# A change to a kernel

A Trainium2 kernel in raw Bass. Each change is traced through the code before it is run; then its result is given, and at the end why.

## The inputs

From the reference program:

~~~python
kernel_name = 'mk_xattn_seq_d1_seqx_r2_03d48e'
~~~

The reference program's inputs, by name, type and shape:

~~~text
x: float32 [4, 1024, 1024]
ctx_2048: float32 [4, 1601, 1024]
mask_Bx1xSxS2_ff0: float32 [4, 1, 1024, 1601]
L0_xattn_Wq: float32 [1024, 1024]
L0_xattn_bq: float32 [1024]
L0_xattn_Wk: float32 [1024, 256]
L0_xattn_bk: float32 [256]
L0_xattn_Wv: float32 [1024, 256]
L0_xattn_bv: float32 [256]
L0_xattn_Wo: float32 [1024, 1024]
L0_xattn_bo: float32 [1024]
L0_xattn_gamma: float32 [1024]
L0_xattn_beta: float32 [1024]
~~~

## The kernel

This version passes the check below. Parts that the changes do not touch are left out, as marked.

~~~python
from contextlib import ExitStack
import numpy as np
import concourse.bass as bass
from concourse import mybir
F32 = mybir.dt.float32
F32R = mybir.dt.float32r
ALU = mybir.AluOpType
ACT = mybir.ActivationFunctionType
P = 128
B, L, H = 4, 1024, 1024
S = 1601
NH, KVH, HD = 32, 8, 32
G = NH // KVH
KV = KVH * HD
KT = H // P
SCALE = float(HD) ** -0.5
# ... lines 17 to 26 stand in the diff
ST = -(-S // P)
SLAST = S - (ST - 1) * P
STACK = 3 * HD
SHIFT = STACK + 3
OQ = 256
MT = B * L // P
FMAX = 3.0e38
FAR = 1.0e37
SPAD = 1604
HALVES = ((0, 400, 400), (800, 1202, 402))
def xattn_program(nc, x, ctx_kv, mask, wq, bq, wk, bk, wv, bv, wo, bo, gamma, beta, out):
    x_flat = x.rearrange("b l h -> (b l) h")
    ctx_flat = ctx_kv.rearrange("b s h -> (b s) h")
# ... lines 40 to 46 stand in the diff
    r_dram = nc.dram_tensor("reciprocals", [NSTEP, G, LQ], F32, kind="Internal").ap()
    with ExitStack() as whole:
        ident = whole.enter_context(nc.sbuf_tensor("ident", [P, P], F32))
        mask_sum = whole.enter_context(nc.sbuf_tensor("mask_sum", [P, MT], F32))
        project(nc, x_flat, ctx_flat, mask_flat, wq, bq, wk, bk, wv, bv, q_dram, k_dram, v_dram, ident, mask_sum)
# ... lines 52 to 57 stand in the diff
        def sem(name):
            return held.enter_context(nc.semaphore(name))
# ... lines 60 to 114 stand in the diff
        full = [sb(f"full{i}", [P, XC]) for i in range(2)]
# ... lines 116 to 125 stand in the diff
        sum_done = sem("sum_done")
        sum_read = sem("sum_read")
        part_hi = sem("part_hi")
# ... lines 129 to 339 stand in the diff
    NROW = G * LQ // P
    LEAD = 6
    LAG = 2
    POOL = (0, 1, 3, 4, 6, 7, 9, 10)
    REST = tuple(st for st in range(ST) if st not in POOL)
    RINGS = (4, 2)
    SUMS_AT = 2
    PACE = [(1, 1, 0, 1) if st == SUMS_AT or (st - LAG) % ST in REST else (1, 0, 1, 0) for st in range(ST)]
    assert sum(map(sum, PACE)) == 2 * NROW
    MIXED_AT, DENOM_AT = 2, 3
    TURN_AT = 10
    NPOOL = len(POOL) - 1
    QB = 4
    NLT = LQ // P
    NB = L // LQ
    def ring(st):
        return (POOL, RINGS[0], 0) if st in POOL else (REST, RINGS[1], RINGS[0])
    def buffer(s, st):
        tiles, size, first = ring(st)
        return first + (s * len(tiles) + tiles.index(st)) % size
    def tile_before(s, st):
        tiles, size, _ = ring(st)
        n = s * len(tiles) + tiles.index(st) - size
        return n // len(tiles), tiles[n % len(tiles)]
    with ExitStack() as held:
        def sb(name, shape, dt=F32):
            return held.enter_context(nc.sbuf_tensor(name, shape, dt))
        def sem(name):
            return held.enter_context(nc.semaphore(name))
        q_sb = [sb(f"q_sb{i}", [SHIFT, G, LQ], F32R) for i in range(QB)]
        k_sb = [sb(f"k_sb{i}", [SHIFT, SPAD], F32R) for i in range(QB)]
        v_sb = [sb(f"v_sb{i}", [P, ST, HD]) for i in range(QB)]
        mask_max = sb("mask_max", [P, NLT, SPAD])
        mask_exp = sb("mask_exp", [P, NLT, S])
# ... lines 374 to 377 left out
        parts = sb("parts", [P, 3, NROW], F32R)
# ... lines 379 to 386 left out
        score = [held.enter_context(nc.psum_tensor(f"score{i}", [P, 2, 512], F32)) for i in range(2)]
        logit = [held.enter_context(nc.psum_tensor(f"logit{i}", [P, LQ], F32)) for i in range(2)]
        mixed = held.enter_context(nc.psum_tensor("mixed", [P, LQ], F32))
# ... lines 390 to 394 left out
        mask_in = [sem(f"mask_in{i}") for i in range(NLT)]
# ... lines 396 to 406 left out
        turn_done = sem("turn_done2")
# ... lines 408 to 410 left out
        exp_done = sem("exp_done")
# ... lines 412 to 417 left out
        mixed_stored = [sem(f"mixed_stored{i}") for i in range(2)]
        denom_stored = [sem(f"denom_stored{i}") for i in range(2)]
        LOGITS0, MIX0, MAX0 = QB * ST * G, QB * ST, 2 * NROW
        block = held.enter_context(nc.Block())
        @block.sync
        def _(sp):
            sp.wait_ge(flag_done, 1)
            any_mask = sp.value_load(flag[0:1, 0:1], min_val=0, max_val=1)
            def load_step(b, lq, n):
                a, j = b * NB + lq, n % QB
                step = a * KVH + n
                sp.wait_ge(logit_done, step * (ST * G) + ST * G)
                sp.sem_inc(sync_seen, 1)
                for r, part in enumerate((0, 1, 0)):
# ... lines 432 to 438 stand in the diff
                cols = slice(n * HD, (n + 1) * HD)
                sp.dma_start(v_sb[j][:, 0:ST - 1, :], v_dram[bass.ds(b * S, (ST - 1) * P), cols].rearrange("(t p) d -> p t d", p=P)).then_inc(v_in[j], 16)
                sp.dma_start(v_sb[j][0:SLAST, ST - 1, :], v_dram[bass.ds(b * S + (ST - 1) * P, SLAST), cols]).then_inc(v_in[j], 16)
            def load_mask(a, lt):
                sp.wait_ge(max_done, a * (2 * NROW * KVH) + 2 * G * (lt + 1))
                sp.sem_inc(sync_seen, 1)
                sp.dma_start(mask_max[:, lt, 0:S], mask_flat[bass.ds(a * LQ + lt * P, P), :]).then_inc(mask_in[lt], 16)
            def mask_landed(a, lt):
                sp.wait_ge(mask_in[lt], a * 16 + 16)
                sp.sem_inc(mask_ready[lt], KVH // QUAD)
            def load_mask_exp(a):
                with sp.If(any_mask > 0):
                    sp.wait_ge(logit_done, a * (KVH * ST * G) + LOGITS0)
                    sp.sem_inc(sync_seen, 1)
                    for lt in range(NLT):
                        sp.dma_start(mask_exp[:, lt, :], mask_flat[bass.ds(a * LQ + lt * P, P), :]).then_inc(mask_exp_in, 16)
            def shift(step, j):
                sp.wait_ge(turn_copied, step + 1)
                sp.sem_inc(sync_seen, 1)
# ... lines 458 to 460 left out
            def store(step, par):
                sp.wait_ge(mixed_copied, step + 1)
                sp.sem_inc(sync_seen, 1)
                sp.dma_start(a_dram[bass.ds(step, 1)].rearrange("a p l -> (a p) l"), mixed_sb[par][:]).then_inc(mixed_stored[par], 16)
                sp.wait_ge(denom_copied, step + 1)
                sp.sem_inc(sync_seen, 1)
                sp.dma_start(d_dram[bass.ds(step, 1)].rearrange("a h l -> (a h) l"), denom_sb[par][0:P:HD, :]).then_inc(denom_stored[par], 16)
            def batch(b, first=False, last=False):
                for lq in range(NB):
                    for n in range(KVH):
                        a = b * NB + lq
                        step = a * KVH + n
# ... lines 473 to 481 left out
                        final = last and lq == NB - 1
# ... lines 483 to 510 left out
        def _(pool):
# ... lines 512 to 514 left out
            for i, k in enumerate(k_sb):
                pool.wait_ge(const_done, 2 + 2 * i)
                nc.gpsimd.memset(k[0:STACK, S:SPAD].bitcast(F32), 0.0).then_inc(const_done, 1)
                pool.wait_ge(const_done, 3 + 2 * i)
                nc.gpsimd.memset(k[STACK:SHIFT, :].bitcast(F32), 1.0).then_inc(const_done, 1)
            def add(quad, s, n):
                step, st = quad * QUAD + s, POOL[n + 1]
                pool.wait_ge(exp_done, quad * (QUAD * ST * G) + (s * ST + st + 1) * G)
                if n == 0:
                    pool.wait_ge(denom_done, step + 1)
                    first = weights[buffer(s, POOL[0])]
                else:
                    pool.wait_ge(pool_added, step * NPOOL + n)
                    first = sum_pool[s % 2]
                nc.gpsimd.tensor_tensor(sum_pool[s % 2][:], first[:], weights[buffer(s, st)][:], ALU.add).then_inc(pool_added, 1)
            pool.wait_ge(flag_done, 1)
            any_mask = pool.value_load(flag[0:1, 0:1], min_val=0, max_val=1)
            with pool.Fori(0, NLQ) as a:
                with pool.If(any_mask > 0):
                    pool.wait_ge(mask_exp_in, a * (16 * NLT) + 16 * NLT)
                    pool.sem_inc(mask_exp_seen, 1)
                    nc.gpsimd.tensor_scalar(mask_exp[:], mask_exp[:], -FAR, None, ALU.max).then_inc(mask_exp_ready, KVH // QUAD)
                for q in range(KVH // QUAD):
                    for s in range(QUAD):
                        for n in range(NPOOL):
                            add(a * (KVH // QUAD) + q, s, n)
        @block.tensor
        def _(pe):
            pe.sem_inc(logit_done, LOGITS0)
            pe.sem_inc(mix_done, MIX0)
            pe.sem_inc(denom_done, 2)
            pe.wait_ge(const_done, 2 + 2 * QB)
            pe.wait_ge(count_done, 1)
            nc.tensor.matmul(denom[0:1, 0:1], count[:], ones[:, 0:1], start=True, stop=True).then_inc(total_done, 1)
            def scores(quad, m, j):
                buf, k = m // NROW % QB, m % NROW
                lt, h = k // G, k % G
                if k == 0 and j == 0:
                    pe.wait_ge(qk_in[buf], quad * 96 + 96 * (m // (NROW * QUAD) + 1))
                if not (isinstance(quad, int) and quad * QUAD * NROW + m == 0):
                    pe.wait_ge(max_done, quad * (2 * QUAD * NROW) + (2 * m + j - 1 + MAX0))
                s0, s1, w = HALVES[j]
                for c, start in enumerate((s0, s1)):
                    last = nc.tensor.matmul(score[j][:, c, 0:w], q_sb[buf][0:STACK, h, lt * P:(lt + 1) * P], k_sb[buf][0:STACK, start:start + w], start=True, stop=True)
                last.then_inc(score_done, 1)
            def turn(quad, s):
# ... lines 561 to 567 stand in the diff
                n = (s * ST + st) * G + h
                if st == 0 and h == 0:
                    pe.wait_ge(shift_in[s], quad * 48 + 48)
                    if masked:
                        pe.wait_ge(mask_exp_ready, quad + 1)
                if not (isinstance(quad, int) and quad == 0 and n < 2):
                    pe.wait_ge(exp_done, quad * (QUAD * ST * G) + (n - 1))
                if st == TURN_AT + 1 and h == 0:
                    step = quad * QUAD + s
                    pe.wait_ge(turn_copied, NSTEP if isinstance(step, int) and step == NSTEP - 1 else step + 2)
                w = min(P, S - st * P)
                keys = slice(st * P, st * P + w)
                bank = logit[h % 2]
                if masked:
                    for lt in range(NLT):
                        nc.tensor.matmul(bank[0:w, lt * P:(lt + 1) * P], mask_exp[:, lt, keys], ident[:], start=(lt == 0), stop=False, skip_group_check=True)
                nc.tensor.matmul(bank[0:w, :], k_sb[s][:, keys], q_sb[s][:, h, :], start=not masked, stop=True, skip_group_check=masked).then_inc(logit_done, 1)
            def sum_heads(out, lhs, rhs, w, start, stop, a=0, b=LQ):
                for h in range(G):
                    last = nc.tensor.matmul(out[h * HD:(h + 1) * HD, a:b], lhs, rhs[0:w, h, a:b], start=start, stop=stop, skip_group_check=b - a < LQ)
                return last
            def mix(quad, tile, a=0, b=LQ):
                s, st = tile // ST % QUAD, tile % ST
                if a == 0:
                    if st == 0:
                        pe.wait_ge(v_in[s], quad * 32 + 32)
                        if not (isinstance(quad, int) and quad * QUAD + s == 0):
                            pe.wait_ge(mixed_copied, quad * QUAD + s)
                    pe.wait_ge(exp_done, quad * (QUAD * ST * G) + (tile + 1) * G)
                w = min(P, S - st * P)
                last = sum_heads(mixed, v_sb[s][0:w, st, :], weights[buffer(s, st)], w, st == 0 and a == 0, st == ST - 1, a, b)
                if b == LQ:
                    last.then_inc(mix_done, 1)
            def total(quad, tile):
# ... lines 602 to 604 left out
                pe.wait_ge(exp_done, quad * (QUAD * ST * G) + (tile + 1) * G)
                w = min(P, S - st * P)
                sum_heads(denom, ones[0:w, :], weights[buffer(s, st)], w, st == REST[0], False)
            def denominators(step, par):
                pe.wait_ge(pool_added, step * NPOOL + NPOOL)
                sum_heads(denom, ones[:], sum_pool[par], P, False, True).then_inc(denom_done, 1)
# ... lines 611 to 656 left out
        def _(dve):
# ... lines 658 to 662 left out
            def maxima(quad, m, j):
# ... lines 664 to 672 left out
                s0, _, w = HALVES[j]
                half, whole = half_max[:, m % 2:m % 2 + 1], row_max[m // NROW % 2][:, h, lt:lt + 1]
# ... lines 675 to 708 left out
        def _(act):
# ... lines 710 to 712 left out
            def exponents(quad, s, st, h):
                n = (s * ST + st) * G + h
                before, old = tile_before(s, st)
# ... lines 716 to 754 left out
def output(nc, x_flat, wo, bo, gamma, beta, a_dram, d_dram, r_dram, out_flat):
    NT = OQ // P
    NOB = B * L // OQ
    with ExitStack() as held:
        def sb(name, shape, dt=F32):
            return held.enter_context(nc.sbuf_tensor(name, shape, dt))
        def sem(name):
            return held.enter_context(nc.semaphore(name))
# ... lines 763 to 776 left out
        acc = [held.enter_context(nc.psum_tensor(f"acc{i}", [P, 2, 512], F32)) for i in range(NT)]
        w_in, rows_in = sem("wo_in"), sem("rows_const_in")
        w_hi_done, w_lo_done = sem("wo_hi_done"), sem("wo_lo_done")
# ... lines 780 to 793 left out
        final = sem("final")
        stored = sem("out_stored")
        free = [sem(f"total_free{i}") for i in range(NT)]
        block = held.enter_context(nc.Block())
        @block.sync
        def _(sp):
            sp.dma_start(dens[:], d_dram.rearrange("a h l -> (a h l)").rearrange("(p n) -> p n", p=P)).then_inc(dens_in, 16)
            sp.dma_start(wo_raw[:], wo.rearrange("(t p) n -> p t n", p=P)).then_inc(w_in, 16)
            for row, src in ((bo_row, bo), (gamma_row, gamma), (beta_row, beta)):
                sp.dma_start(row[:], src.partition_broadcast(P)).then_inc(rows_in, 16)
            sp.wait_ge(dens_recip, 1)
            sp.dma_start(r_dram.rearrange("a h l -> (a h l)").rearrange("(p n) -> p n", p=P), dens[:]).then_inc(dens_out, 16)
            sp.wait_ge(dens_out, 16)
            def load_block(i, j):
                sp.wait_ge(a_lo_done, i * 2 + (j + 1))
                cols = slice(j * OQ, (j + 1) * OQ)
                sp.dma_start(a_in[j][:], a_dram[bass.ds(i * KVH, KVH), :, cols].rearrange("k p l -> p k l")).then_inc(a_landed[j], 16)
                for h in range(G):
                    sp.dma_start(r_in[j][h * HD:(h + 1) * HD], r_dram[bass.ds(i * KVH, KVH), h, cols].partition_broadcast(HD)).then_inc(a_landed[j], 16)
            def load_x(i, j):
                for t in range(NT):
                    sp.wait_ge(total_done, i * (2 * NT) + (j * NT + t + 1))
                    sp.dma_start(resid[t][:], x_flat[bass.ds(i * (2 * OQ) + (j * OQ + t * P), P), :]).then_inc(x_landed[t], 16)
            for j in range(2):
                load_block(0, j)
            with sp.Fori(0, NOB // 2 - 1) as i:
                for j in range(2):
                    load_x(i, j)
                    load_block(i + 1, j)
            for j in range(2):
                load_x(NOB // 2 - 1, j)
        @block.tensor
        def _(pe):
            pe.sem_inc(proj_done, 2 * NT)
            pe.wait_ge(w_lo_done, KVH)
            with pe.Fori(0, NOB // 2) as i:
                for j in range(2):
                    pe.wait_ge(a_lo_done, i * 2 + (j + 3))
                    for t in range(NT):
                        pe.wait_ge(total_done, i * (2 * NT) + (j * NT + t + 1))
                        cols = slice(t * P, (t + 1) * P)
                        for n in range(2):
                            out_cols = slice(n * 512, (n + 1) * 512)
                            terms = [(a, w, k) for a, w in ((a_hi[j], wo_hi), (a_lo[j], wo_hi), (a_hi[j], wo_lo)) for k in range(KVH)]
                            for m, (a, w, k) in enumerate(terms):
                                last = nc.tensor.matmul(acc[t][:, n, :], a[:, k, cols], w[:, k, out_cols], start=(m == 0), stop=(m == len(terms) - 1))
                        last.then_inc(proj_done, 1)
        @block.scalar
        def _(act):
            act.wait_ge(w_in, 16)
            for k in range(KVH):
                nc.scalar.copy(wo_hi[:, k, :], wo_raw[:, k, :]).then_inc(w_hi_done, 1)
            act.wait_ge(eps_done, 1)
            def split_hi(pair, j):
                act.wait_ge(normed_done, pair * 2 + (j + 1))
                act.wait_ge(proj_done, (pair * 2 + j) * NT + NT)
                nc.scalar.copy(a_hi[j][:], a_in[j][:]).then_inc(a_hi_done, 1)
            def deviations(pair, j):
                for t in range(NT):
                    act.wait_ge(chain, ((pair * 2 + j) * NT + (t + 1)) * 3)
                    nc.scalar.activation(spread[t][:, 0:1], moments[t][:, 1:2], ACT.Sqrt, bias=eps[:]).then_inc(std_done, 1)
            split_hi(0, 0)
            with act.Fori(0, NOB // 2 - 1) as i:
                split_hi(i, 1)
                deviations(i, 0)
                split_hi(i + 1, 0)
                deviations(i, 1)
            split_hi(NOB // 2 - 1, 1)
            deviations(NOB // 2 - 1, 0)
            deviations(NOB // 2 - 1, 1)
# ... lines 864 to 875 left out
            def split_lo(i, j):
                dve.wait_ge(a_hi_done, i * 2 + (j + 1))
                nc.vector.tensor_tensor(a_lo[j][:], a_in[j][:], a_hi[j][:].bitcast(F32), ALU.subtract).then_inc(a_lo_done, 1)
# ... lines 879 to 911 left out
        def _(pool):
            nc.gpsimd.memset(eps[:], EPS).then_inc(eps_done, 1)
            for t in range(NT):
                pool.sem_inc(free[t], 1)
            pool.wait_ge(rows_in, 48)
            def add_bias(i, j, t):
                pool.wait_ge(x_landed[t], i * 32 + (j * 16 + 16))
                nc.gpsimd.tensor_tensor(resid[t][:], resid[t][:], bo_row[:], ALU.add).then_inc(resid_done, 1)
            with pool.Fori(0, NOB // 2) as i:
                for j in range(2):
                    for t in range(NT):
                        add_bias(i, j, t)
                    for t in range(NT):
                        n = i * (2 * NT) + (j * NT + t)
                        pool.wait_ge(scaled, n * 2 + 2)
                        nc.gpsimd.tensor_tensor(total[t][:], total[t][:], beta_row[:], ALU.add).then_inc(final, 1)
                        pool.wait_ge(final, n + 1)
                        pool.dma_start(out_flat[bass.ds(i * (2 * OQ) + (j * OQ + t * P), P), :], total[t][:]).then_inc(stored, 16)
                        pool.wait_ge(stored, n * 16 + 16)
                        pool.sem_inc(free[t], 1)
# ... lines 932 to 945 left out
~~~

## The check

Each version is built for the chip and then run in the instruction-level simulator with its race detector on. The run must end, and the outputs must be finite and agree with the reference within bounds. A version can fail by a data race, a semaphore race, a deadlock, NaN or inf, wrong values, a read of memory that it has not written, or a refusal by the build. The simulator fills memory that was never written with NaN and refuses most reads of bytes that still belong to an earlier tile.

## Change 1, to the kernel above

~~~diff
--- before.py
+++ after.py
@@ -17,10 +17,7 @@
 EPS = 1e-6
 XC = 512
 NXC = B * L // XC
-CC = 402
-CSTART = (0, 400, 800, S - CC)
-NCC = len(CSTART)
-VSUB = (0, 128, 256, CC - P)
+NCC = -(-B * S // XC)
 LQ = 512
 NLQ = B * L // LQ
 NSTEP = NLQ * KVH
@@ -40,7 +37,7 @@
     mask_flat = mask.rearrange("b o l s -> (b o l) s")
     out_flat = out.rearrange("b l h -> (b l) h")
     q_dram = nc.dram_tensor("q_parts", [NLQ, KVH, 2, P, LQ], F32, kind="Internal").ap()
-    k_dram = nc.dram_tensor("k_parts", [B, 2, KV, S], F32, kind="Internal").ap()
+    k_dram = nc.dram_tensor("k_parts", [2, KV, B * S], F32, kind="Internal").ap()
     v_dram = nc.dram_tensor("v_rows", [B * S, KV], F32, kind="Internal").ap()
     a_dram = nc.dram_tensor("weighted", [NSTEP, P, LQ], F32, kind="Internal").ap()
     d_dram = nc.dram_tensor("denominators", [NSTEP, G, LQ], F32, kind="Internal").ap()
@@ -52,6 +49,34 @@
         attend(nc, mask_flat, q_dram, k_dram, v_dram, a_dram, d_dram, ident, mask_sum)
         output(nc, x_flat, wo, bo, gamma, beta, a_dram, d_dram, r_dram, out_flat)
 def project(nc, x_flat, ctx_flat, mask_flat, wq, bq, wk, bk, wv, bv, q_dram, k_dram, v_dram, ident, mask_sum):
+    XG, KG = KT, KV // P
+    CG = KG + XC // P
+    BESIDE = {"x": [(t,) for t in range(KT)], "ctx": [(0, 1), (2, 3), (4,), (5,), (6,), (7,)]}
+    HALF = H // 2
+    MPC = MT // NXC
+    def chunk(kind, c):
+        return c if kind == "ctx" else c + NCC
+    def sums(kind, c):
+        return c * CG if kind == "ctx" else c * XG + NCC * CG
+    def parts(kind, c):
+        return c * KG if kind == "ctx" else c * XG + NCC * KG
+    def start(c):
+        return B * S - XC if isinstance(c, int) and c == NCC - 1 else c * XC
+    def bank(kind, par, g):
+        return ((par * CG if kind == "ctx" else NCC * CG) + g) % 4
+    def final(kind, c):
+        return kind == "x" and isinstance(c, int) and c == NXC - 1
+    def all_chunks(engine, step):
+        with engine.Fori(0, NCC // 2 - 1) as i:
+            for par in range(2):
+                step("ctx", i * 2 + par, par)
+        for c in range(NCC - 3, NCC):
+            step("ctx", c, c % 2)
+        with engine.Fori(0, NXC // 2 - 1) as i:
+            for par in range(2):
+                step("x", i * 2 + par, (par + NCC) % 2)
+        for c in range(NXC - 2, NXC):
+            step("x", c, (c + NCC) % 2)
     with ExitStack() as held:
         def sb(name, shape, dt=F32):
             return held.enter_context(nc.sbuf_tensor(name, shape, dt))
@@ -60,55 +85,9 @@
         wq_hi, wq_lo = sb("wq_hi", [P, KT, H], F32R), sb("wq_lo", [P, KT, H], F32R)
         wk_hi, wk_lo = sb("wk_hi", [P, KT, KV], F32R), sb("wk_lo", [P, KT, KV], F32R)
         wv_hi, wv_lo = sb("wv_hi", [P, KT, KV], F32R), sb("wv_lo", [P, KT, KV], F32R)
-        bq_col, bk_col = sb("bq_col", [P, KT]), sb("bk_col", [P, KV // P])
+        bq_col, bk_col = sb("bq_col", [P, KT]), sb("bk_col", [P, KG])
         bq_scaled = sb("bq_scaled", [P, KT])
         bv_row = sb("bv_row", [P, KV])
-        with ExitStack() as staging:
-            w_raw = staging.enter_context(nc.sbuf_tensor("w_raw", [P, KT, H], F32))
-            kv_raw = staging.enter_context(nc.sbuf_tensor("kv_raw", [P, 2, KT, KV], F32))
-            wq_in, wk_in, wv_in, bias_in = (staging.enter_context(nc.semaphore(n)) for n in ("wq_in", "wk_in", "wv_in", "bias_in"))
-            w_hi_done, w_lo_done = (staging.enter_context(nc.semaphore(n)) for n in ("w_hi_done", "w_lo_done"))
-            ident_zero, ident_done = (staging.enter_context(nc.semaphore(n)) for n in ("ident_zero", "ident_done"))
-            parts = (
-                (wq_in, w_raw[:], wq_hi, wq_lo),
-                (wk_in, kv_raw[:, 0], wk_hi, wk_lo),
-                (wv_in, kv_raw[:, 1], wv_hi, wv_lo),
-            )
-            block = staging.enter_context(nc.Block())
-            @block.sync
-            def _(sp):
-                sp.dma_start(w_raw[:], wq.rearrange("(t p) n -> p t n", p=P)).then_inc(wq_in, 16)
-                sp.dma_start(kv_raw[:, 0], wk.rearrange("(t p) n -> p t n", p=P)).then_inc(wk_in, 16)
-                sp.dma_start(kv_raw[:, 1], wv.rearrange("(t p) n -> p t n", p=P)).then_inc(wv_in, 16)
-                with nc.allow_non_contiguous_dma(reason="biases by column"):
-                    sp.dma_start(bq_col[:], bq.rearrange("(c p) -> p c", p=P)).then_inc(bias_in, 16)
-                    sp.dma_start(bk_col[:], bk.rearrange("(c p) -> p c", p=P)).then_inc(bias_in, 16)
-                sp.dma_start(bv_row[:], bv.partition_broadcast(P)).then_inc(bias_in, 16)
-            @block.scalar
-            def _(act):
-                for raw_in, raw, hi, _ in parts:
-                    act.wait_ge(raw_in, 16)
-                    for t in range(KT):
-                        nc.scalar.copy(hi[:, t, :], raw[:, t, :]).then_inc(w_hi_done, 1)
-            @block.vector
-            def _(dve):
-                n = 0
-                for _, raw, hi, lo in parts:
-                    for t in range(KT):
-                        n += 1
-                        dve.wait_ge(w_hi_done, n)
-                        nc.vector.tensor_tensor(lo[:, t, :], raw[:, t, :], hi[:, t, :].bitcast(F32), ALU.subtract).then_inc(w_lo_done, 1)
-                dve.wait_ge(bias_in, 48)
-                nc.vector.tensor_scalar(bq_scaled[:], bq_col[:], SCALE, None, ALU.mult).then_inc(w_lo_done, 1)
-                dve.wait_ge(w_lo_done, 3 * KT + 1)
-            @block.gpsimd
-            def _(pool):
-                nc.gpsimd.memset(ident[:], 0.0).then_inc(ident_zero, 1)
-                pool.wait_ge(ident_zero, 1)
-                nc.gpsimd.affine_select(out=ident[:], in_=ident[:], compare_op=ALU.not_equal, fill=1.0, base=0,
-                                        pattern=[[-1, P]], channel_multiplier=1).then_inc(ident_done, 1)
-                pool.wait_ge(ident_done, 1)
-        MPC = MT // (B * NCC)
         rows = sb("rows", [P, XC // P, H])
         t_hi = [sb(f"t_hi{i}", [P, KT, XC], F32R) for i in range(2)]
         t_lo = [sb(f"t_lo{i}", [P, KT, XC], F32R) for i in range(2)]
@@ -116,10 +95,21 @@
         o_hi = [sb(f"o_hi{i}", [P, XC], F32R) for i in range(2)]
         o_lo = [sb(f"o_lo{i}", [P, XC], F32R) for i in range(2)]
         v_out = [sb(f"v_out{i}", [P, KV]) for i in range(2)]
-        mask_tile = [sb(f"mask_tile{i}", [P, S]) for i in range(MPC)]
+        landing = sb("landing", [P, 2 * S])
+        LAND = 2 * S // H
         turned = [held.enter_context(nc.psum_tensor(f"turned{i}", [P, XC], F32)) for i in range(2)]
         summed = [held.enter_context(nc.psum_tensor(f"summed{i}", [P, XC], F32)) for i in range(4)]
-        rows_in = sem("rows_in")
+        w_pieces = [(w.rearrange("(t p) n -> p t n", p=P)[:, t:t + n], hi[:, t:t + n, :], lo[:, t:t + n, :])
+                    for w, hi, lo, n in ((wk, wk_hi, wk_lo, H // KV), (wv, wv_hi, wv_lo, H // KV), (wq, wq_hi, wq_lo, 1))
+                    for t in range(0, KT, n)]
+        KVW = 2 * KT * KV // H
+        W_RUNS = (range(KVW), range(KVW, KVW + 3), range(KVW + 3, KVW + 6), range(KVW + 6, len(w_pieces)))
+        w_in = [sem(f"w_in{i}") for i in range(LAND)]
+        w_hi_done, w_lo_done = sem("w_hi_done"), sem("w_lo_done")
+        bias_in = sem("bias_in")
+        bias_done = sem("bias_done")
+        ident_zero, ident_done = sem("ident_zero"), sem("ident_done")
+        rows_in = [sem(f"rows_in{i}") for i in range(2)]
         turn_done = sem("turn_done")
         hi_done = sem("hi_done")
         lo_done = sem("lo_done")
@@ -129,211 +119,213 @@
         part_lo = sem("part_lo")
         part_stored = sem("part_stored")
         v_stored = sem("v_stored")
-        mask_in = sem("mask_tile_in")
+        mask_in = [sem(f"mask_tile_in{i}") for i in range(2)]
         mask_summed = sem("mask_summed")
         mask_seen = sem("mask_seen")
         part_free = [sem(f"part_free{i}") for i in range(2)]
         v_free = [sem(f"v_free{i}") for i in range(2)]
-        XG, CG = KT, KV // P + len(VSUB)
-        NX_SLICE, NX_SUM, NX_PART = NXC * KT, NXC * XG, NXC * XG // 2
-        def slices(kind, c):
-            return c * KT if kind == "x" else c * KT + NX_SLICE
-        def sums(kind, c):
-            return c * XG if kind == "x" else c * CG + NX_SUM
-        def landed(kind, c):
-            return c * 16 + 16 if kind == "x" else c * 32 + (16 * NXC + 32)
-        def width(kind):
-            return XC if kind == "x" else CC
         block = held.enter_context(nc.Block())
         @block.sync
         def _(sp):
-            def load_x(c):
-                sp.dma_start(rows[:], x_flat[bass.ds(c * XC, XC), :].rearrange("(t p) h -> p t h", p=P)).then_inc(rows_in, 16)
-            load_x(0)
-            with sp.Fori(1, NXC) as c:
-                sp.wait_ge(turn_done, c * KT)
-                load_x(c)
-            with sp.Fori(0, B) as b:
-                for n, start in enumerate(CSTART):
-                    sp.wait_ge(turn_done, b * (NCC * KT) + (NX_SLICE + n * KT))
-                    sp.dma_start(rows[:, 0:3, :], ctx_flat[bass.ds(b * S + start, 3 * P), :].rearrange("(t p) h -> p t h", p=P)).then_inc(rows_in, 16)
-                    sp.dma_start(rows[0:CC - 3 * P, 3, :], ctx_flat[bass.ds(b * S + (start + 3 * P), CC - 3 * P), :]).then_inc(rows_in, 16)
+            def load(kind, c, half):
+                u = chunk(kind, c)
+                if not (isinstance(u, int) and u == 0):
+                    sp.wait_ge(turn_done, u * KT + (half - 1) * KT // 2)
+                src, first = (ctx_flat, start(c)) if kind == "ctx" else (x_flat, c * XC)
+                cols = slice(half * HALF, (half + 1) * HALF)
+                sp.dma_start(rows[:, :, cols], src[bass.ds(first, XC), cols].rearrange("(t p) h -> p t h", p=P)).then_inc(rows_in[half], 16)
+            def load_mask(c, j):
+                tile = c * MPC + j
+                sp.wait_ge(mask_summed, tile + 1)
+                sp.dma_start(landing[:, j % 2 * S:(j % 2 + 1) * S], mask_flat[bass.ds(tile * P, P), :]).then_inc(mask_in[j % 2], 16)
+            def step(kind, c, par):
+                following = ("x", 0) if isinstance(c, int) and (kind, c) == ("ctx", NCC - 1) else (kind, c + 1)
+                for half in range(2):
+                    if kind == "x":
+                        for j in ((0, 1, 2), (3,))[half]:
+                            load_mask(c, j)
+                    if not final(kind, c):
+                        load(*following, half)
+            for half in range(2):
+                load("ctx", 0, half)
+            with nc.allow_non_contiguous_dma(reason="biases by column"):
+                sp.dma_start(bq_col[:], bq.rearrange("(c p) -> p c", p=P)).then_inc(bias_in, 16)
+                sp.dma_start(bk_col[:], bk.rearrange("(c p) -> p c", p=P)).then_inc(bias_in, 16)
+            sp.dma_start(bv_row[:], bv.partition_broadcast(P)).then_inc(bias_in, 16)
+            all_chunks(sp, step)
         @block.tensor
         def _(pe):
-            pe.sem_inc(sum_done, 2 * XG)
-            def turn(kind, c):
-                n0 = slices(kind, c)
-                pe.wait_ge(rows_in, landed(kind, c))
-                for t in range(KT):
-                    pe.wait_ge(lo_done, n0 + (t + 1))
-                    for at in range(0, width(kind), P):
-                        w = min(P, width(kind) - at)
-                        last = nc.tensor.transpose(turned[t % 2][:, at:at + w], rows[0:w, at // P, t * P:(t + 1) * P], ident[0:w, 0:w])
-                    last.then_inc(turn_done, 1)
+            pe.sem_inc(sum_done, 1)
+            pe.wait_ge(ident_done, 1)
+            def turn(u, t):
+                if t % (KT // 2) == 0:
+                    pe.wait_ge(rows_in[t // (KT // 2)], u * 16 + 16)
+                pe.wait_ge(lo_done, u * KT + (t + 1))
+                for a in range(XC // P):
+                    last = nc.tensor.transpose(turned[t % 2][:, a * P:(a + 1) * P], rows[:, a, t * P:(t + 1) * P], ident[:])
+                last.then_inc(turn_done, 1)
             def three(acc, pairs):
-                n = 0
-                for lhs, rhs in pairs:
+                for n, (lhs, rhs) in enumerate(pairs):
                     last = nc.tensor.matmul(acc, lhs, rhs, start=(n == 0), stop=(n == len(pairs) - 1))
-                    n += 1
                 last.then_inc(sum_done, 1)
-            def multiply(kind, c, par):
-                n0, g = sums(kind, c), 0
-                off = 0 if kind == "x" else par * CG
-                pe.wait_ge(lo_done, slices(kind, c) + (KT + 2))
+            def step(kind, c, par):
+                u = chunk(kind, c)
                 hi, lo = t_hi[par], t_lo[par]
-                w_hi, w_lo, tiles = (wq_hi, wq_lo, KT) if kind == "x" else (wk_hi, wk_lo, KV // P)
-                for ct in range(tiles):
-                    pe.wait_ge(sum_read, n0 + (g + 1))
-                    cols = slice(ct * P, (ct + 1) * P)
-                    three(summed[(off + g) % 4][:, 0:width(kind)],
-                          [(w[:, t, cols], m[:, t, 0:width(kind)]) for w, m in ((w_hi, hi), (w_hi, lo), (w_lo, hi)) for t in range(KT)])
-                    g += 1
-                if kind == "ctx":
-                    for v0 in VSUB:
-                        pe.wait_ge(sum_read, n0 + (g + 1))
-                        three(summed[(off + g) % 4][:, 0:KV],
-                              [(m[:, t, v0:v0 + P], w[:, t, :]) for m, w in ((hi, wv_hi), (lo, wv_hi), (hi, wv_lo)) for t in range(KT)])
-                        g += 1
-            turn("x", 0)
+                for g, beside in enumerate(BESIDE[kind]):
+                    if not final(kind, c):
+                        for t in beside:
+                            turn(u + 1, t)
+                    if g == 0:
+                        pe.wait_ge(lo_done, u * KT + (KT + 2))
+                    pe.wait_ge(sum_read, sums(kind, c) + (g + 1))
+                    acc = summed[bank(kind, par, g)]
+                    if kind == "x" or g < KG:
+                        w_hi, w_lo = (wq_hi, wq_lo) if kind == "x" else (wk_hi, wk_lo)
+                        cols = slice(g * P, (g + 1) * P)
+                        three(acc[:], [(w[:, t, cols], m[:, t, :]) for w, m in ((w_hi, hi), (w_hi, lo), (w_lo, hi)) for t in range(KT)])
+                    else:
+                        cols = slice((g - KG) * P, (g - KG + 1) * P)
+                        three(acc[:, 0:KV], [(m[:, t, cols], w[:, t, :]) for m, w in ((hi, wv_hi), (lo, wv_hi), (hi, wv_lo)) for t in range(KT)])
+            for t in range(KT):
+                turn(0, t)
+            pe.wait_ge(w_lo_done, KVW)
+            with pe.Fori(0, NCC // 2 - 1) as i:
+                for par in range(2):
+                    step("ctx", i * 2 + par, par)
+            for c in range(NCC - 3, NCC):
+                step("ctx", c, c % 2)
+            pe.wait_ge(w_lo_done, KVW + KT)
             with pe.Fori(0, NXC // 2 - 1) as i:
                 for par in range(2):
-                    turn("x", i * 2 + (par + 1))
-                    multiply("x", i * 2 + par, par)
-            turn("x", NXC - 1)
-            multiply("x", NXC - 2, 0)
-            turn("ctx", 0)
-            multiply("x", NXC - 1, 1)
-            with pe.Fori(0, B * NCC // 2 - 1) as i:
-                for par in range(2):
-                    turn("ctx", i * 2 + (par + 1))
-                    multiply("ctx", i * 2 + par, par)
-            turn("ctx", B * NCC - 1)
-            multiply("ctx", B * NCC - 2, 0)
-            multiply("ctx", B * NCC - 1, 1)
+                    step("x", i * 2 + par, (par + NCC) % 2)
+            for c in range(NXC - 2, NXC):
+                step("x", c, (c + NCC) % 2)
         @block.scalar
         def _(act):
-            def split_hi(kind, c, par):
-                n0 = slices(kind, c)
-                before = c * XG + XG if kind == "x" else (c + 9) * XG if isinstance(c, int) and c < 2 else c * CG + (NX_SUM + 2 * XG - CG)
-                act.wait_ge(sum_done, before)
-                for t in range(KT):
-                    act.wait_ge(turn_done, n0 + (t + 1))
-                    nc.scalar.copy(t_hi[par][:, t, 0:width(kind)], turned[t % 2][:, 0:width(kind)]).then_inc(hi_done, 1)
-            def parts_hi(kind, c, par):
-                n0 = sums(kind, c) + 2 * XG
-                off = 0 if kind == "x" else par * CG
-                if kind == "ctx":
-                    if not (isinstance(c, int) and c == 0):
-                        act.wait_ge(mask_summed, c * MPC)
-                    for j in range(MPC):
-                        act.dma_start(mask_tile[j][:], mask_flat[bass.ds(c * (MPC * P) + j * P, P), :]).then_inc(mask_in, 16)
-                for g in range(KT if kind == "x" else KV // P):
-                    act.wait_ge(sum_done, n0 + (g + 1))
-                    seq = c * (XG // 2) + g // 2 if kind == "x" else c + NX_PART
-                    act.wait_ge(part_free[g % 2], seq + 1)
-                    acc = summed[(off + g) % 4][:, 0:width(kind)]
-                    if kind == "x":
-                        ins = nc.scalar.activation(o_hi[g % 2][:, 0:XC], acc, ACT.Identity, bias=bq_scaled[:, g:g + 1], scale=SCALE)
-                    else:
-                        ins = nc.scalar.activation(o_hi[g % 2][:, 0:CC], acc, ACT.Identity, bias=bk_col[:, g:g + 1])
-                    ins.then_inc(part_hi, 1)
-            split_hi("x", 0, 0)
-            with act.Fori(0, NXC // 2 - 1) as i:
-                for par in range(2):
-                    split_hi("x", i * 2 + (par + 1), 1 - par)
-                    parts_hi("x", i * 2 + par, par)
-            split_hi("x", NXC - 1, 1)
-            parts_hi("x", NXC - 2, 0)
-            split_hi("ctx", 0, 0)
-            parts_hi("x", NXC - 1, 1)
-            split_hi("ctx", 1, 1)
-            parts_hi("ctx", 0, 0)
-            with act.Fori(0, B * NCC // 2 - 1) as i:
-                split_hi("ctx", i * 2 + 2, 0)
-                parts_hi("ctx", i * 2 + 1, 1)
-                split_hi("ctx", i * 2 + 3, 1)
-                parts_hi("ctx", i * 2 + 2, 0)
-            parts_hi("ctx", B * NCC - 1, 1)
+            def landed(n):
+                hi = w_pieces[n][1]
+                return landing[:, n % LAND * H:(n % LAND + 1) * H].rearrange("p (t n) -> p t n", t=hi.shape[1])
+            def load_weights(pieces):
+                for n in pieces:
+                    if n >= LAND:
+                        act.wait_ge(w_lo_done, n - LAND + 1)
+                    act.dma_start(landed(n), w_pieces[n][0]).then_inc(w_in[n % LAND], 16)
+            def split_weights_hi(pieces):
+                for n in pieces:
+                    act.wait_ge(w_in[n % LAND], n // LAND * 16 + 16)
+                    nc.scalar.copy(w_pieces[n][1], landed(n)).then_inc(w_hi_done, 1)
+            load_weights(range(LAND))
+            def split_hi(u, t, par):
+                act.wait_ge(turn_done, u * KT + (t + 1))
+                nc.scalar.copy(t_hi[par][:, t, :], turned[t % 2][:]).then_inc(hi_done, 1)
+            def step(kind, c, par):
+                u, n0 = chunk(kind, c), sums(kind, c)
+                act.wait_ge(sum_done, n0 + 1)
+                for g, beside in enumerate(BESIDE[kind]):
+                    if not final(kind, c):
+                        for t in beside:
+                            split_hi(u + 1, t, 1 - par)
+                    if kind == "ctx" and isinstance(c, int) and g == 2:
+                        split_weights_hi(W_RUNS[c - NCC + 4])
+                    if kind == "x" or g < KG:
+                        act.wait_ge(sum_done, n0 + (g + 2))
+                        act.wait_ge(part_free[g % 2], c + 1 if kind == "ctx" else c * (XG // 2) + (NCC + g // 2 + 1))
+                        acc = summed[bank(kind, par, g)][:]
+                        if kind == "x":
+                            ins = nc.scalar.activation(o_hi[g % 2][:], acc, ACT.Identity, bias=bq_scaled[:, g:g + 1], scale=SCALE)
+                        else:
+                            ins = nc.scalar.activation(o_hi[g % 2][:], acc, ACT.Identity, bias=bk_col[:, g:g + 1])
+                        ins.then_inc(part_hi, 1)
+                if kind == "ctx" and isinstance(c, int) and c < NCC - 1:
+                    load_weights(W_RUNS[c - NCC + 5])
+            for t in range(KT):
+                split_hi(0, t, 0)
+            load_weights(range(LAND, KVW))
+            split_weights_hi(W_RUNS[0])
+            load_weights(W_RUNS[1])
+            act.wait_ge(bias_in, 48)
+            act.wait_ge(bias_done, 1)
+            all_chunks(act, step)
         @block.vector
         def _(dve):
             dve.sem_inc(lo_done, 2)
             dve.sem_inc(sum_read, 4)
-            def split_lo(kind, c, par):
-                n0 = slices(kind, c)
-                for t in range(KT):
-                    dve.wait_ge(hi_done, n0 + (t + 1))
-                    w = width(kind)
-                    nc.vector.tensor_tensor(t_lo[par][:, t, 0:w], turned[t % 2][:, 0:w], t_hi[par][:, t, 0:w].bitcast(F32), ALU.subtract).then_inc(lo_done, 1)
-            def parts_lo(kind, c, par):
-                n0 = sums(kind, c)
-                p0 = c * XG if kind == "x" else c * (KV // P) + NXC * XG
-                off = 0 if kind == "x" else par * CG
-                w, tiles = (XC, KT) if kind == "x" else (CC, KV // P)
-                for g in range(tiles):
-                    dve.wait_ge(part_hi, p0 + (g + 1))
-                    acc = summed[(off + g) % 4][:, 0:w]
-                    if kind == "x":
-                        ins = nc.vector.tensor_scalar(full[g % 2][:, 0:w], acc, SCALE, bq_scaled[:, g:g + 1], ALU.mult, ALU.add)
+            dve.sem_inc(mask_summed, 2)
+            def split_lo(u, t, par):
+                dve.wait_ge(hi_done, u * KT + (t + 1))
+                nc.vector.tensor_tensor(t_lo[par][:, t, :], turned[t % 2][:], t_hi[par][:, t, :].bitcast(F32), ALU.subtract).then_inc(lo_done, 1)
+            def split_weights_lo(pieces):
+                for n in pieces:
+                    _, hi, lo = w_pieces[n]
+                    dve.wait_ge(w_hi_done, n + 1)
+                    raw = landing[:, n % LAND * H:(n % LAND + 1) * H].rearrange("p (t n) -> p t n", t=hi.shape[1])
+                    nc.vector.tensor_tensor(lo, raw, hi.bitcast(F32), ALU.subtract).then_inc(w_lo_done, 1)
+            def sum_mask(c, j):
+                dve.wait_ge(mask_in[j % 2], c * (8 * MPC) + (j // 2 + 1) * 16)
+                dve.sem_inc(mask_seen, 1)
+                nc.vector.tensor_reduce(mask_sum[:, bass.ds(c * MPC + j, 1)], landing[:, j % 2 * S:(j % 2 + 1) * S], mybir.AxisListType.X, ALU.add,
+                                        apply_absolute_value=True).then_inc(mask_summed, 1)
+            def step(kind, c, par):
+                u, n0 = chunk(kind, c), sums(kind, c)
+                for g, beside in enumerate(BESIDE[kind]):
+                    if not final(kind, c):
+                        for t in beside:
+                            split_lo(u + 1, t, 1 - par)
+                    if kind == "ctx" and isinstance(c, int) and g == 2:
+                        split_weights_lo(W_RUNS[c - NCC + 4])
+                    acc = summed[bank(kind, par, g)]
+                    if kind == "x" or g < KG:
+                        dve.wait_ge(part_hi, parts(kind, c) + (g + 1))
+                        if kind == "x":
+                            ins = nc.vector.tensor_scalar(full[g % 2][:], acc[:], SCALE, bq_scaled[:, g:g + 1], ALU.mult, ALU.add)
+                        else:
+                            ins = nc.vector.tensor_scalar(full[g % 2][:], acc[:], bk_col[:, g:g + 1], None, ALU.add)
+                        ins.then_inc(sum_read, 1)
+                        dve.wait_ge(sum_read, n0 + (g + 5))
+                        nc.vector.tensor_tensor(o_lo[g % 2][:], full[g % 2][:], o_hi[g % 2][:].bitcast(F32), ALU.subtract).then_inc(part_lo, 1)
                     else:
-                        ins = nc.vector.tensor_scalar(full[g % 2][:, 0:w], acc, bk_col[:, g:g + 1], None, ALU.add)
-                    ins.then_inc(sum_read, 1)
-                    dve.wait_ge(sum_read, n0 + (g + 5))
-                    nc.vector.tensor_tensor(o_lo[g % 2][:, 0:w], full[g % 2][:, 0:w], o_hi[g % 2][:, 0:w].bitcast(F32), ALU.subtract).then_inc(part_lo, 1)
-                if kind == "ctx":
-                    for j in range(len(VSUB)):
-                        g = tiles + j
-                        dve.wait_ge(sum_done, n0 + (g + 1 + 2 * XG))
-                        dve.wait_ge(v_free[j % 2], c * 2 + (j // 2 + 1))
-                        nc.vector.tensor_tensor(v_out[j % 2][:], summed[(off + g) % 4][:, 0:KV], bv_row[:], ALU.add).then_inc(sum_read, 1)
-                    dve.wait_ge(mask_in, c * (16 * MPC) + 16 * MPC)
-                    dve.sem_inc(mask_seen, MPC)
-                    for j in range(MPC):
-                        nc.vector.tensor_reduce(mask_sum[:, bass.ds(c * MPC + j, 1)], mask_tile[j][:], mybir.AxisListType.X, ALU.add, apply_absolute_value=True).then_inc(mask_summed, 1)
-            split_lo("x", 0, 0)
-            with dve.Fori(0, NXC // 2 - 1) as i:
-                for par in range(2):
-                    split_lo("x", i * 2 + (par + 1), 1 - par)
-                    parts_lo("x", i * 2 + par, par)
-            split_lo("x", NXC - 1, 1)
-            parts_lo("x", NXC - 2, 0)
-            split_lo("ctx", 0, 0)
-            parts_lo("x", NXC - 1, 1)
-            with dve.Fori(0, B * NCC // 2 - 1) as i:
-                for par in range(2):
-                    split_lo("ctx", i * 2 + (par + 1), 1 - par)
-                    parts_lo("ctx", i * 2 + par, par)
-            split_lo("ctx", B * NCC - 1, 1)
-            parts_lo("ctx", B * NCC - 2, 0)
-            parts_lo("ctx", B * NCC - 1, 1)
-            dve.wait_ge(mask_summed, MT)
+                        j = g - KG
+                        dve.wait_ge(sum_done, n0 + (g + 2))
+                        dve.wait_ge(v_free[j % 2], c * (XC // P // 2) + (j // 2 + 1))
+                        nc.vector.tensor_tensor(v_out[j % 2][:], acc[:, 0:KV], bv_row[:], ALU.add).then_inc(sum_read, 1)
+                    if kind == "x" and g % 2:
+                        sum_mask(c, g // 2)
+            for t in range(KT):
+                split_lo(0, t, 0)
+            split_weights_lo(W_RUNS[0])
+            dve.wait_ge(bias_in, 48)
+            nc.vector.tensor_scalar(bq_scaled[:], bq_col[:], SCALE, None, ALU.mult).then_inc(bias_done, 1)
+            dve.wait_ge(bias_done, 1)
+            all_chunks(dve, step)
+            dve.wait_ge(mask_summed, 2 + MT)
         @block.gpsimd
         def _(pool):
+            nc.gpsimd.memset(ident[:], 0.0).then_inc(ident_zero, 1)
+            pool.wait_ge(ident_zero, 1)
+            nc.gpsimd.affine_select(out=ident[:], in_=ident[:], compare_op=ALU.not_equal, fill=1.0, base=0,
+                                    pattern=[[-1, P]], channel_multiplier=1).then_inc(ident_done, 1)
             for i in range(2):
                 pool.sem_inc(part_free[i], 1)
                 pool.sem_inc(v_free[i], 1)
-            with pool.Fori(0, NXC) as c:
-                for g in range(KT):
-                    pool.wait_ge(part_lo, c * XG + (g + 1))
+            def step(kind, c, par):
+                p0 = parts(kind, c)
+                for g in range(XG if kind == "x" else KG):
+                    pool.wait_ge(part_lo, p0 + (g + 1))
                     for n, part in enumerate((o_hi, o_lo)):
-                        dst = q_dram[bass.ds(c, 1), g, n].rearrange("a p l -> (a p) l")
+                        if kind == "x":
+                            dst = q_dram[bass.ds(c, 1), g, n].rearrange("a p l -> (a p) l")
+                        else:
+                            dst = k_dram[n, g * P:(g + 1) * P, bass.ds(start(c), XC)]
                         pool.dma_start(dst, part[g % 2][:].bitcast(F32)).then_inc(part_stored, 16)
-                    pool.wait_ge(part_stored, c * (32 * XG) + 32 * (g + 1))
+                    pool.wait_ge(part_stored, p0 * 32 + 32 * (g + 1))
                     pool.sem_inc(part_free[g % 2], 1)
-            with pool.Fori(0, B) as b:
-                for n, start in enumerate(CSTART):
-                    for g in range(KV // P):
-                        seq = NXC * XG + n * (KV // P) + g + 1
-                        pool.wait_ge(part_lo, b * (NCC * KV // P) + seq)
-                        for m, part in enumerate((o_hi, o_lo)):
-                            dst = k_dram[bass.ds(b, 1), m, g * P:(g + 1) * P, start:start + CC].rearrange("b p s -> (b p) s")
-                            pool.dma_start(dst, part[g % 2][:, 0:CC].bitcast(F32)).then_inc(part_stored, 16)
-                        pool.wait_ge(part_stored, b * (32 * NCC * KV // P) + 32 * seq)
-                        pool.sem_inc(part_free[g % 2], 1)
-                    for j, v0 in enumerate(VSUB):
-                        pool.wait_ge(sum_read, b * (NCC * CG) + (NX_SUM + n * CG + KV // P + j + 1 + 4))
-                        pool.dma_start(v_dram[bass.ds(b * S + (start + v0), P), :], v_out[j % 2][:]).then_inc(v_stored, 16)
-                        pool.wait_ge(v_stored, b * (16 * NCC * len(VSUB)) + 16 * (n * len(VSUB) + j + 1))
+                if kind == "ctx":
+                    for j in range(XC // P):
+                        pool.wait_ge(sum_read, sums(kind, c) + (KG + j + 1 + 4))
+                        pool.dma_start(v_dram[bass.ds(start(c) + j * P, P), :], v_out[j % 2][:]).then_inc(v_stored, 16)
+                        pool.wait_ge(v_stored, c * (16 * XC // P) + 16 * (j + 1))
                         pool.sem_inc(v_free[j % 2], 1)
+            all_chunks(pool, step)
 def attend(nc, mask_flat, q_dram, k_dram, v_dram, a_dram, d_dram, ident, mask_sum):
     QUAD = 4
     NQUAD = NSTEP // QUAD
@@ -432,7 +424,7 @@
                     src = q_dram[bass.ds(a, 1), n, part].rearrange("a (h d) l -> (a d) h l", d=HD)
                     sp.dma_start(q_sb[j][r * HD:(r + 1) * HD].bitcast(F32), src).then_inc(qk_in[j], 16)
                 for r, part in enumerate((0, 0, 1)):
-                    src = k_dram[bass.ds(b, 1), part, n * HD:(n + 1) * HD, :].rearrange("b d s -> (b d) s")
+                    src = k_dram[part, n * HD:(n + 1) * HD, bass.ds(b * S, S)]
                     sp.dma_start(k_sb[j][r * HD:(r + 1) * HD, 0:S].bitcast(F32), src).then_inc(qk_in[j], 16)
                 sp.wait_ge(mix_done, step * ST + ST)
                 sp.sem_inc(sync_seen, 1)
@@ -561,7 +553,7 @@
                 step = quad * QUAD + s
                 pe.wait_ge(rest_done, step * 4 + 4)
                 if not (isinstance(step, int) and step == 0):
-                    pe.wait_ge(exp_done, quad * (QUAD * ST * G) + ((s - 1) * ST + TURN_AT + 1) * G)
+                    pe.wait_ge(exp_done, quad * (QUAD * ST * G) + (((s - 1) * ST + TURN_AT) * G + 3))
                 pe.sem_inc(parts_seen, 1)
                 nc.tensor.transpose(logit[0][0:3 * NROW, 0:P], parts[:].bitcast(F32).rearrange("p a r -> p (a r)"), ident[:]).then_inc(turn_done, 1)
             def logits(quad, s, st, h, masked):
~~~

### Trace

1. The hunks, in order.
 - Constants: `CC`, `CSTART` and `VSUB` go; `NCC = -(-B * S // XC)` = ceil(6404/512) = 13.
 - `k_dram` becomes `[2, KV, B*S]`.
 - `project` gains helper functions (`chunk`, `sums`, `parts`, `start`, `bank`, `all_chunks`). Order is now ctx chunks 0..12, then x chunks 0..7.
 - The weight staging block goes. Weights now land in pieces in `landing` [128, 3202], shared with the mask tiles. New semaphores are `w_in[3]` and `bias_done`; `w_hi_done`, `w_lo_done`, `bias_in` and `ident_*` move out of the staging block, and `rows_in` and `mask_in` become lists of two.
 - All five engine programs of `project` are rewritten around `step`.
 - `attend`: the k load reads the new layout, and the wait before the transpose in `turn` is one less.

2. Constants. XG = 8, KG = 2, CG = 2+4 = 6, MPC = 32//8 = 4. `sums`: ctx 6c, x 8c+78. `parts`: ctx 2c, x 8c+26. `chunk`: ctx c, x c+13. The ctx Fori runs 5 trips (c 0..9), then 10, 11, 12; the x Fori runs 3 trips (c 0..5), then 6, 7. Parity is u % 2 throughout, since x passes `(c + NCC) % 2`. Banks: 6c mod 4 is 0 or 2, equal to par*6 mod 4; x starts at 78 mod 4 = 2. The four-bank rotation is continuous. Closes.

3. Does the last ctx chunk overrun? `start(12)` = 6404-512 = 5892, so it covers 5892..6403. It rewrites 5892..6143, which chunk 11 also wrote. The pool waits `part_stored` to p0*32+32(g+1) after each pair and `v_stored` after each v store, so the second write follows the landed first one, with the same values. Closes.

4. Rows. `load(kind, c, half)` waits `turn_done` at u*8-4 for half 0 and u*8 for half 1. For u = 1 that is 4 and 8: half 0 is columns 0..511, read by turns t = 0..3 of chunk 0. Matmul-type instructions complete in program order (the Trainium skill, TensorE page), so the counts mean what they say. `rows_in[half]` rises 16 per chunk and PE waits u*16+16; one load is in flight per semaphore. Closes.

5. Start of PE. `turn(0, t)` waits `ident_done` 1, `rows_in` 16 and `lo_done` t+1. With `dve.sem_inc(lo_done, 2)`, turns 0 and 1 start free and turn 2 needs `lo_done` 3, meaning `split_lo(0,0)` done. ACT `split_hi(0,t,0)` waits `turn_done` t+1; DVE waits `hi_done` t+1. The eight tiles of chunk 0 run through. PE then stands at `pe.wait_ge(w_lo_done, KVW)`.

6. Weight pieces. `w_pieces` holds wk with n = H//KV = 4, t = 0, 4 (2 pieces), wv likewise (2), and wq with n = 1 (8): 12 in all. `LAND = 2 * S // H` = 3202//1024 = 3. `KVW = 2 * KT * KV // H` = 4096//1024 = 4. So `W_RUNS` = 0..3, 4..6, 7..9, 10..11. Each piece is 1024 fp32 per partition, in slot n % 3.

7. Can ACT get through its first lines? Its program order is:
 - `load_weights(range(LAND))`: pieces 0, 1, 2; `n >= LAND` is false, so there is no wait.
 - eight `split_hi(0, t, 0)`, which complete by step 5.
 - `load_weights(range(LAND, KVW))` = `range(3, 4)`, piece 3. Here 3 >= 3, so `act.wait_ge(w_lo_done, n - LAND + 1)` is a wait for `w_lo_done` >= 1.
 - only afterwards `split_weights_hi(W_RUNS[0])`, whose first copy does `.then_inc(w_hi_done, 1)`.
 Who raises `w_lo_done` to 1? Its only increment is in DVE `split_weights_lo`, on piece 0, after `dve.wait_ge(w_hi_done, n + 1)` = 1. Who raises `w_hi_done`? Only the ACT copy in `split_weights_hi`, which stands after ACT's wait.

8. Could anything break that ring? There is no `sem_inc` on `w_lo_done` or `w_hi_done` in the PE, DVE, pool or sync programs of `project`; the initial increments cover `sum_done`, `lo_done`, `sum_read`, `mask_summed`, `part_free` and `v_free`. The semaphores of those names in `output` belong to a different scope, entered after `project`. ACT's wait sits in its own instruction stream ahead of the copies; waits block that stream in order. If KVW had been at most 3, the range would be empty; it is 4. Thus ACT waits on DVE, DVE on ACT, PE on `w_lo_done` >= 4, and the pool on `part_lo` >= 1. Sync stops at `load("ctx", 2, 0)`, which needs `turn_done` 12 while PE stays at 8. The cycle holds on every schedule.

9. Remaining places, briefly. Mask tiles share `landing` with pieces 10 and 11. Sync's `load_mask(0, 0)` waits `mask_summed` >= 1, already met by the initial 2, and follows only `turn_done` >= 104, i.e. the turns of chunk 12, made during step ctx 11. Pieces 10 and 11 (columns 1024..3071) are loaded at the end of ACT's step 11 and split in step 12. Tile 0 covers columns 0..1600, so it overlaps piece 10. DVE's later splits do not order it: `turn(12,7)` implies only `split_lo(12,5)`. That is a data race in text, but it lies far beyond the stuck point.

10. `attend`. The k source `k_dram[part, n*32:(n+1)*32, ds(b*S, S)]` matches what the pool writes, `k_dram[n, g*P:(g+1)*P, ds(start(c), XC)]`. The turn wait drops from (TURN_AT+1)*G to TURN_AT*G+3: `logit[0]` serves h = 0 and 2, and the third exponent of that tile is h = 2, so the bank has been read. Closes.

11. Space. `landing` at 12808 bytes replaces two mask tiles of 6404 bytes each (old MPC = 32//16 = 2). The staging buffers were scoped and released. No growth that matters.

12. Weighing. The landing race of step 9 needs execution past ctx chunk 11, which is never reached. The wait for `w_lo_done` >= 1 ahead of the only copies that can lead to it is met first and on every schedule, after chunk 0 has been transposed. The forecast is a deadlock in the first phase, with ACT at the load of weight piece 3.

Verdict before the run: it deadlocks (chance of passing: 2 in 100).

### Result

The version deadlocked.

~~~text
DeadlockException: Deadlock detected!
simulate(): machine quiescent with 10 timeline(s) still parked — deadlock:
  Core 0: DVE waits for ACT, ACT waits for DVE.
  The program has branches, so an instruction said to be still to come may never run.
  Core 0: DVE is stuck at I-2938 (TensorTensor, kernel.py:262): w_hi_done (Sem103) is 0 and must be >= 1. ACT I-2436 (TensorCopy, kernel.py:216) would add 1, but comes 1 instruction after I-2434, where ACT is stuck; 11 more instructions would add to it.
  Core 0: ACT is stuck at I-2434 (DMACopy, kernel.py:212): w_lo_done (Sem104) is 0 and must be >= 1. DVE I-2938 (TensorTensor, kernel.py:262) would add 1, but DVE is stuck at it; 11 more instructions would add to it.
  Core 0: SP is stuck at I-23738 (FusedRegOps, just before kernel.py:136): turn_done (Sem111) is 8 and must be >= 12. PE I-344 (Matmult, kernel.py:165) would add 1, but comes 7 instructions after I-323, where PE is stuck; 63 more instructions would add to it.
  Core 0: PL is stuck at I-23801 (FusedRegOps, just before kernel.py:319): part_lo (Sem117) is 0 and must be >= 1. DVE I-2978 (TensorTensor, kernel.py:285) would add 1, but comes 14 instructions after I-2938,
~~~

## Trying a fix

Step 7 found it: ACT's I-2434 loads piece 3, awaiting `w_lo_done` 1, ahead of copy I-2436 that DVE's I-2938 needs. Copies 0 to 2 must precede it. Sync repeats the slip: `load_mask(c, 2)` precedes rows its awaited sum needs. Step 9's overlap needs a wait.

~~~diff
--- before.py
+++ after.py
@@ -142,9 +142,11 @@
                 following = ("x", 0) if isinstance(c, int) and (kind, c) == ("ctx", NCC - 1) else (kind, c + 1)
                 for half in range(2):
+                    if not final(kind, c):
+                        load(*following, half)
                     if kind == "x":
                         for j in ((0, 1, 2), (3,))[half]:
                             load_mask(c, j)
-                    if not final(kind, c):
-                        load(*following, half)
+                if kind == "ctx" and isinstance(c, int) and c == NCC - 1:
+                    sp.wait_ge(w_lo_done, len(w_pieces))
             for half in range(2):
                 load("ctx", 0, half)
@@ -241,6 +243,7 @@
             for t in range(KT):
                 split_hi(0, t, 0)
+            split_weights_hi(range(LAND))
             load_weights(range(LAND, KVW))
-            split_weights_hi(W_RUNS[0])
+            split_weights_hi(range(LAND, KVW))
             load_weights(W_RUNS[1])
             act.wait_ge(bias_in, 48)
~~~

Copies 0 to 2 let DVE raise `w_lo_done`, so piece 3 can land. Each half of the next rows now goes out before the masks beside it; `sum_mask(c, 0)` and `sum_mask(c, 1)` need only half 0. Sync's wait for 12 stands after both loads of x chunk 0, which DVE's last weight splits need, and keeps masks off pieces 9 to 11. Space is unchanged. The left-out lines of `attend` are the main remaining risk. Chance of passing: 84 in 100.

The patched version passed the check.

The run confirms that the patched version ends with no race reported and with right values on these inputs, though it was not run on a chip. The patch cures the fault. "Copies 0 to 2 must precede it" is too strong: `n - LAND + 1` is 1 for piece 3, so only copy 0 must. Placing copies 1 and 2 ahead of that load as well is more order than its wait needs. The two parts of the sync hunk were not tested alone.

## Why change 1 failed

Waits block an engine's stream in order, as the code and the message show: a wait that stands ahead of the work that alone can satisfy it never ends. Before the change, `w_raw` and `kv_raw` held every weight without reuse of a slot, and the mask tiles had buffers of their own.

A chip would hang too; the Trainium skill's hang page lists unsatisfiable semaphore waits as a cause.

The trace in hindsight. Step 7 decided the case, with step 8 showing that no other increment breaks the ring.

The race of step 9 (mask tile 0 over piece 10) is real in the code, but no run reached it unpatched. In the patched version `sp.wait_ge(w_lo_done, len(w_pieces))` orders it.

The trace missed a second deadlock, which no run reached either: `load_mask(c, 2)` needs `mask_summed` 4c+3, hence `sum_mask(c, 0)`. That stands behind `split_lo(u + 1, 0, ...)`, whose rows sync loads only after that mask. The patched version issues each half of the rows first.

The deadlocks and the race rest on printed lines; step 10's wait also rests on left-out lines of `attend`, and the patched version keeps that wait unchanged.

To carry over. When staged loads reuse a few slots, compare the piece count with the slot count: a reload that waits for a slot's consumer must come, in its engine's own order, after any work of that same engine that feeds that consumer. When another buffer's loads join the same queue, trace what each wait holds back behind it.
